# A change to a kernel

A Trainium2 kernel in Tile for eight cores. Each change is traced through the code before it is run; then its result is given, and at the end why.

## The inputs

From the reference program:

~~~python
kernel_name = 'mk_macaron_d2_jaxref_r4_6ea76e'
~~~

The reference program's inputs, by name, type and shape, before any split over the cores:

~~~text
L0_attn_x: bfloat16 [8, 1024, 256]
L0_attn_w_qkv: bfloat16 [256, 768]
L0_attn_w_out: bfloat16 [256, 256]
L0_attn_b_out: bfloat16 [256]
L0_ffn_Wr: bfloat16 [256, 8]
L0_ffn_br: bfloat16 [8]
L0_ffn_W_up: bfloat16 [4, 256, 682]
L0_ffn_b_up: bfloat16 [4, 682]
L0_ffn_W_down: bfloat16 [8, 682, 256]
L0_ffn_b_down: bfloat16 [8, 256]
L1_attn_ln_gamma: bfloat16 [256]
L1_attn_ln_beta: bfloat16 [256]
L1_attn_in_proj_w: bfloat16 [1024, 256]
L1_attn_conv_w: bfloat16 [512, 1, 4]
L1_attn_conv_b: bfloat16 [512]
L1_attn_x_proj_w: bfloat16 [96, 512]
L1_attn_dt_proj_w: bfloat16 [512, 64]
L1_attn_dt_proj_b: bfloat16 [512]
L1_attn_A_log: bfloat16 [512, 16]
L1_attn_D: bfloat16 [512]
L1_attn_out_proj_w: bfloat16 [256, 512]
L1_ffn_W_r: bfloat16 [256, 256]
L1_ffn_W_k: bfloat16 [256, 256]
L1_ffn_W_v: bfloat16 [256, 256]
L1_ffn_mu_r: bfloat16 [256]
L1_ffn_mu_k: bfloat16 [256]
~~~

## The kernel

This version passes the check below.

~~~python
import concourse.bass as bass
from concourse import mybir
from concourse.masks import make_identity
from concourse.kernels.custom_comms.mesh import tile_mesh_allgather_device, tile_mesh_alltoall_device
F = mybir.dt.float32
B = mybir.dt.bfloat16
ALU = mybir.AluOpType
ACT = mybir.ActivationFunctionType
AX = mybir.AxisListType
GROUPS = [list(range(8))]
NT, D, E, FF = 8, 256, 8, 682
BIG = 3.0e38
LIMIT = 3600.0
FT, BT = 52.0, 24.0
KF = [128, 128, 128, 128, 128, 42]
def input_shard_spec():
    return {"L0_attn_x": (("core_a", "core_b", "hbm"), None, None)}
def run(gen):
    for _ in gen:
        pass
class Stream:
    def __init__(self, gen, total):
        self.gen, self.total, self.t, self.done = gen, total, 0.0, False
    def step(self):
        try:
            self.t += next(self.gen)
        except StopIteration:
            self.done = True
def weave(*streams, until=None):
    while True:
        live = [s for s in streams if not s.done]
        if not live or (until is not None and until.done):
            return
        min(live, key=lambda s: s.t / s.total).step()
class K:
    def __init__(self, tc, ins, outs, pools):
        self.tc, self.nc, self.ins, self.outs = tc, tc.nc, ins, outs
        self.cp, self.wp, self.ps, self.dp = pools
    def const(self, shape, dt, name):
        return self.cp.tile(shape, dt, name=name, tag=name)
    def work(self, shape, dt, tag, bufs=2):
        return self.wp.tile(shape, dt, name=tag, tag=tag, bufs=bufs)
    def pconst(self, shape, dt, name):
        return self.pp.tile(shape, dt, name=name, tag=name, bufs=1)
    def pwork(self, shape, dt, tag, bufs=2):
        return self.pp.tile(shape, dt, name=tag, tag=tag, bufs=bufs)
    def mm(self, shape=(128, 512), dt=F, tag="mm"):
        return self.ps.tile(list(shape), dt, name=tag, tag=tag, bufs=2)
    def ring(self, pool, *tags, bufs=1):
        n = [0]
        def alloc(shape=(128, 512), dt=F):
            n[0] += 1
            t = tags[n[0] % len(tags)]
            return pool.tile(list(shape), dt, name=t, tag=t, bufs=bufs)
        return alloc
    def setup(self):
        nc, ins = self.nc, self.ins
        c, pc = self.const, self.pconst
        self.xin = [pc([128, 4, D], B, f"xin{h}") for h in range(2)]
        x = ins["L0_attn_x"]
        for h in range(2):
            nc.sync.dma_start(self.xin[h][:], x[0, 512 * h:512 * h + 512].rearrange("(t p) d -> p t d", p=128))
        self.Wr = c([128, 2, E], B, "Wr")
        nc.sync.dma_start(self.Wr[:], ins["L0_ffn_Wr"].rearrange("(k p) e -> p k e", p=128))
        self.br = c([128, E], B, "br")
        nc.sync.dma_start(self.br[:], ins["L0_ffn_br"][:].unsqueeze(0).to_broadcast([128, E]))
        self.mhalf = c([128, 4], F, "mhalf")
        nc.gpsimd.memset(self.mhalf[:], -0.5)
        self.ident = c([128, 128], B, "ident")
        make_identity(nc, self.ident[:])
        self.ones = c([128, 128], B, "ones")
        nc.gpsimd.memset(self.ones[:], 1.0)
        self.stage = c([128, 128], B, "stage")
        nc.gpsimd.memset(self.stage[:], 0.0)
        bu = ins["L0_ffn_b_up"]
        nc.sync.dma_start(self.stage[0:20, :], bu[:, 0:640].rearrange("g (f p) -> g f p", p=128))
        nc.sync.dma_start(self.stage[20:24, 0:42], bu[:, 640:682])
        self.Wup = []
        for g in range(4):
            w = c([128, 2, 768], B, f"Wup{g}")
            nc.gpsimd.memset(w[:, :, FF:768], 0.0)
            nc.sync.dma_start(w[:, :, 0:FF], ins["L0_ffn_W_up"][g].rearrange("(k p) f -> p k f", p=128))
            self.Wup.append(w)
        self.Wd = c([128, E, 6, D], B, "Wd")
        nc.gpsimd.memset(self.Wd[:, :, 5, :], 0.0)
        for e in range(E):
            nc.sync.dma_start(self.Wd[:, e, 0:5, :], ins["L0_ffn_W_down"][e, 0:640].rearrange("(f p) h -> p f h", p=128))
        nc.sync.dma_start(self.Wd[0:42, :, 5, :], ins["L0_ffn_W_down"][:, 640:682].rearrange("e p h -> p e h"))
        nc.sync.dma_start(self.Wd[42:43, :, 5, :], ins["L0_ffn_b_down"][:, :].unsqueeze(0))
        self.mid5 = []
        for g in range(4):
            t = c([128, 512], B, f"mid{g}5")
            nc.gpsimd.memset(t[:], 0.0)
            nc.gpsimd.memset(t[32:64, :], 1.0)
            self.mid5.append(t)
        self.wqkv = pc([128, 2, 768], B, "wqkv")
        nc.sync.dma_start(self.wqkv[:], ins["L0_attn_w_qkv"].rearrange("(k p) e -> p k e", p=128))
        self.vrow = {}
        r = 24
        for nm, n in (("L1_attn_ln_gamma", 2), ("L1_attn_ln_beta", 2), ("L1_attn_conv_b", 4), ("L1_attn_dt_proj_b", 4),
                      ("L1_attn_D", 4), ("L1_ffn_mu_r", 2), ("L1_ffn_mu_k", 2)):
            self.vrow[nm] = r
            r += n
    def setup_late(self):
        nc, ins = self.nc, self.ins
        c, pc = self.const, self.pconst
        self.stage2 = c([128, 128], B, "stage2")
        nc.gpsimd.memset(self.stage2[:], 0.0)
        for nm, r in self.vrow.items():
            n = ins[nm].shape[0] // 128
            nc.sync.dma_start(self.stage2[r:r + n, :], ins[nm].rearrange("(f p) -> f p", p=128))
        self.wo = pc([128, 2, D], B, "wo")
        nc.sync.dma_start(self.wo[:], ins["L0_attn_w_out"].rearrange("(k p) e -> p k e", p=128))
        self.bo = pc([1, 2, D], B, "bo")
        nc.sync.dma_start(self.bo[:], ins["L0_attn_b_out"][:].unsqueeze(0).unsqueeze(0).to_broadcast([1, 2, D]))
        self.wnat = {}
        for nm, key, nb in (("L1_ffn_W_r", "wr", 2), ("L1_ffn_W_k", "wk", 2), ("L1_ffn_W_v", "wv", 2), ("L1_attn_in_proj_w", "win", 8)):
            t = pc([128, nb, D], B, "nat_" + key)
            nc.sync.dma_start(t[:], ins[nm].rearrange("(b p) d -> p b d", p=128))
            self.wnat[key] = t
        t = pc([128, 2, 512], B, "nat_wout")
        nc.sync.dma_start(t[:], ins["L1_attn_out_proj_w"].rearrange("(b p) d -> p b d", p=128))
        self.wnat["wout"] = t
        t = pc([96, 512], B, "nat_xp")
        nc.sync.dma_start(t[:], ins["L1_attn_x_proj_w"][:, :])
        self.wnat["xp"] = t
        t = pc([128, 4, 64], B, "nat_dtp")
        nc.sync.dma_start(t[:], ins["L1_attn_dt_proj_w"].rearrange("(b p) r -> p b r", p=128))
        self.wnat["dtp"] = t
        self.alog = pc([128, 4, 16], B, "alog")
        nc.sync.dma_start(self.alog[:], ins["L1_attn_A_log"].rearrange("(b p) n -> p b n", p=128))
        self.convw = pc([128, 4, 4], B, "convw")
        nc.sync.dma_start(self.convw[:], ins["L1_attn_conv_w"].rearrange("(b p) o k -> p b (o k)", p=128))
        self.mask = pc([128, 128], B, "cmask")
        nc.gpsimd.memset(self.mask[:], BIG)
        nc.gpsimd.affine_select(self.mask[:], self.mask[:], pattern=[[1, 128]], compare_op=ALU.is_ge, fill=0.0, base=0, channel_multiplier=-1)
        self.mask2 = pc([128, 128], F, "cmask2")
        nc.gpsimd.memset(self.mask2[:], BIG)
        nc.gpsimd.affine_select(self.mask2[:], self.mask2[:], pattern=[[-1, 128]], compare_op=ALU.is_ge, fill=-BIG, base=0, channel_multiplier=1)
        self.nsel = pc([128, 4, 16], B, "nsel")
        nc.gpsimd.memset(self.nsel[:], 0.0)
        for g in range(4):
            for j in range(4):
                nc.gpsimd.memset(self.nsel[32 * j:32 * j + 32, g, 4 * g + j:4 * g + j + 1], 1.0)
    def make_grid(self):
        nc = self.nc
        self.grid = self.const([128, 6, 15], F, "grid")
        g0 = self.grid[:, 0, :]
        nc.gpsimd.iota(g0, [[1, 15]], base=1, channel_multiplier=0, allow_small_or_imprecise_dtypes=True)
        for r in range(5, -1, -1):
            nc.vector.tensor_scalar(self.grid[:, r, :], g0, 16.0 ** -(r + 1), None, ALU.mult)
    def make_vec(self):
        nc = self.nc
        p = self.mm((128, 128), B)
        nc.tensor.transpose(p[:, 0:24], self.stage[0:24, :], self.ident[0:24, 0:24])
        self.bup = self.const([128, 24], F, "bup")
        nc.vector.tensor_copy(self.bup[:], p[:, 0:24])
    def make_vec_late(self):
        nc = self.nc
        p = self.mm((128, 128), B)
        nc.tensor.transpose(p[:, 0:44], self.stage2[0:44, :], self.ident[0:44, 0:44])
        self.vec = self.const([128, 44], F, "vec")
        nc.vector.tensor_copy(self.vec[:], p[:, 0:44])
    def v(self, nm, i):
        r = self.vrow[nm] + i
        return self.vec[:, r:r + 1]
    def setup_attn(self):
        nc, c = self.nc, self.pconst
        self.wq = c([128, 2, 16, 32], B, "wq")
        self.wk = c([128, 2, 16, 32], B, "wk")
        for w, o, s in ((self.wq, 0, 0.25), (self.wk, 256, 1.0)):
            nc.gpsimd.memset(w[:], 0.0)
            for k in range(2):
                nc.vector.tensor_scalar(w[:, k, :, 0:16], self.wqkv[:, k, o:o + 256].rearrange("p (h i) -> p h i", i=16), s, None, ALU.mult)
        self.V = c([128, NT, 16, 32], B, "V")
        nc.gpsimd.memset(self.V[:, :, :, 16:32], 0.0)
        nc.gpsimd.memset(self.V[:, :, :, 16:17], 1.0)
        self.kq = {}
    def tpose(self, dst, srcs, scale=None, eng="v"):
        nc = self.nc
        p = self.mm((128, 512), B)
        off, n = 0, srcs[0].shape[1]
        for s in srcs:
            m = s.shape[0]
            nc.tensor.transpose(p[0:n, off:off + m], s, self.ident[0:m, 0:m])
            off += m
        if scale is None:
            nc.vector.tensor_copy(dst, p[0:n, 0:off])
        else:
            for d_, sc in zip(dst, scale):
                nc.vector.tensor_scalar(d_, p[0:n, 0:off], sc, None, ALU.mult)
    def setup_l1(self):
        nc, c = self.nc, self.const
        om = c([128, 4], F, "om")
        r = self.vrow["L1_ffn_mu_r"]
        nc.vector.tensor_scalar(om[:], self.vec[:, r:r + 4], -1.0, 1.0, ALU.mult, ALU.add)
        self.rk = {}
        for key, o in (("wr", 0), ("wk", 2)):
            cur, prv = c([128, 2, D], B, key + "T"), c([128, 2, D], B, key + "Tp")
            for k in range(2):
                self.tpose((cur[:, k, :], prv[:, k, :]), [self.wnat[key][:, b, 128 * k:128 * k + 128] for b in range(2)],
                           scale=(self.vec[:, r + o + k:r + o + k + 1], om[:, o + k:o + k + 1]))
                yield 1.0
            self.rk[key] = (cur, prv)
        self.wvT = c([128, 2, D], B, "wvT")
        for k in range(2):
            self.tpose((self.wvT[:, k, :],), [self.wnat["wv"][:, b, 128 * k:128 * k + 128] for b in range(2)], scale=(0.25,))
            yield 0.6
        cw = c([128, 4, 4], F, "cw")
        nc.vector.tensor_copy(cw[:], self.convw[:])
        self.WcT = []
        for tap in range(4):
            t = c([128, 2, 512], B, f"WcT{tap}")
            sc = self.pwork([128, 4, D], B, "Yexp", self.ybufs)
            for b in range(4):
                nc.gpsimd.tensor_scalar(sc[:, b, :], self.wnat["win"][:, b, :], cw[:, b, tap:tap + 1], 1.0, ALU.mult, ALU.mult)
            yield 0.5
            for k in range(2):
                self.tpose(t[:, k, :], [sc[:, b, 128 * k:128 * k + 128] for b in range(4)])
                yield 0.6
            self.WcT.append(t)
        self.WzT = c([128, 2, 512], B, "WzT")
        for k in range(2):
            self.tpose(self.WzT[:, k, :], [self.wnat["win"][:, 4 + b, 128 * k:128 * k + 128] for b in range(4)])
            yield 0.6
        self.xpT = c([128, 4, 96], B, "xpT")
        for b in range(4):
            self.tpose(self.xpT[:, b, :], [self.wnat["xp"][:, 128 * b:128 * b + 128]])
            yield 0.6
        self.dtT = c([64, 512], B, "dtT")
        self.tpose(self.dtT[:], [self.wnat["dtp"][:, b, :] for b in range(4)])
        yield 0.6
        self.woT = c([128, 4, D], B, "woT")
        for b in range(4):
            self.tpose(self.woT[:, b, :], [self.wnat["wout"][:, q, 128 * b:128 * b + 128] for q in range(2)])
            yield 0.6
        self.A = c([128, 4, 16], F, "A")
        nc.scalar.activation(self.A[:], self.alog[:], ACT.Exp)
        nc.vector.tensor_scalar(self.A[:], self.A[:], -1.0, None, ALU.mult)
        self.diagD = []
        for b in range(4):
            t = c([128, 128], B, f"diagD{b}")
            nc.vector.tensor_scalar(t[:], self.ident[:], self.v("L1_attn_D", b), None, ALU.mult)
            self.diagD.append(t)
    def stats(self, x, eps=1e-5):
        nc, n = self.nc, x.shape[1]
        mv = self.work([128, 4, 2], F, "mv", 6)
        sts = []
        for i in range(n):
            st = self.work([128, 6], F, "bnst", 4)
            nc.vector.bn_stats(st[:], x[:, i, :])
            sts.append(st)
        for i in range(n):
            nc.vector.bn_aggr(mv[:, i, :], sts[i][:])
        return mv, self.rsqrt(mv[:, 0:n, 1], eps)
    def rsqrt(self, var, eps):
        nc, n = self.nc, var.shape[1]
        ve = self.work([128, 4], F, "ve", 6)
        nc.gpsimd.tensor_scalar(ve[:, 0:n], var, 1.0, eps, ALU.mult, ALU.add)
        rs = self.work([128, 4], F, "rs", 6)
        nc.gpsimd.tensor_tensor(rs[:, 0:n], ve[:, 0:n], self.mhalf[:, 0:n], ALU.pow)
        return rs
    def normT(self, x, dst, ps, evac="v", lag=1.0):
        nc, n = self.nc, x.shape[1]
        mv, rs = self.stats(x)
        yield lag
        xn = self.work([128, 4, D], B, "xn", 3)
        for i in range(n):
            nc.vector.tensor_scalar(xn[:, i, :], x[:, i, :], mv[:, i, 0:1], rs[:, i:i + 1], ALU.subtract, ALU.mult)
        yield 1.0
        yield from self.tposeN(xn, dst, n, ps, evac)
    def tposeN(self, xn, dst, n, ps, evac="v"):
        nc = self.nc
        per = 2 if n <= 2 else 1
        for q in range(0, 2, per):
            p = ps((128, per, 128 * n), B)
            for k in range(per):
                for i in range(n):
                    nc.tensor.transpose(p[:, k, 128 * i:128 * i + 128], xn[:, i, 128 * (q + k):128 * (q + k) + 128], self.ident[:])
            if evac[q % len(evac)] == "a":
                nc.scalar.activation(dst[:, q:q + per, :], p[:], ACT.Copy)
            else:
                nc.vector.tensor_copy(dst[:, q:q + per, :], p[:])
            yield 1.0
    def scores(self, x, S, t0, xnT, ps, evac="av"):
        nc, n = self.nc, x.shape[1]
        yield from self.normT(x, xnT, ps, evac)
        p = ps((128, n, E))
        for i in range(n):
            for k in range(2):
                nc.tensor.matmul(p[:, i, :], xnT[:, k, 128 * i:128 * i + 128], self.Wr[:, k, :], start=(k == 0), stop=(k == 1))
        lg = self.work([128, n, E], F, "slog")
        nc.vector.tensor_tensor(lg[:], p[:], self.br[:].unsqueeze(1).to_broadcast([128, n, E]), ALU.add)
        yield 1.0
        m = self.work([128, n], F, "smax")
        nc.vector.tensor_reduce(m[:], lg[:], AX.X, ALU.max)
        sh = self.work([128, n, E], F, "sshift")
        nc.vector.tensor_tensor(sh[:], lg[:], m[:].unsqueeze(2).to_broadcast([128, n, E]), ALU.subtract)
        ex = self.work([128, n, E], F, "sexp")
        nc.scalar.activation(ex[:], sh[:], ACT.Exp)
        yield 1.0
        sm = self.work([128, n], F, "ssum")
        nc.vector.tensor_reduce(sm[:], ex[:], AX.X, ALU.add)
        rc = self.work([128, n], F, "srec")
        nc.vector.reciprocal(rc[:], sm[:])
        nc.vector.tensor_tensor(S[:, t0:t0 + n, :], ex[:], rc[:].unsqueeze(2).to_broadcast([128, n, E]), ALU.mult)
        yield 1.0
    def up(self, xnT, c, g, f, mid, ps):
        nc = self.nc
        p = ps()
        for k in range(2):
            nc.tensor.matmul(p[:], self.Wup[g][:, k, 128 * f:128 * f + 128], xnT[:, k, :], start=(k == 0), stop=(k == 1))
        if c == 1 and self.mid1 is not None:
            t = self.mid1[g, f]
        else:
            t = self.mid5[g] if f == 5 else self.mp.tile([128, 512], B, name=f"mid{g}{f}", tag=f"mid{g}{f}", bufs=1)
        n = KF[f]
        r = 5 * g + f if f < 5 else 20 + g
        nc.scalar.activation(t[0:n, :], p[0:n, :], ACT.Silu, bias=self.bup[0:n, r:r + 1])
        mid[c, g, f] = t
    def down_psum(self, t, g, mid, ps):
        nc = self.nc
        c, i = divmod(t, 4)
        p = ps()
        for f in range(6):
            nc.tensor.matmul(p[:], mid[c, g, f][:, 128 * i:128 * i + 128], self.Wd[:, 2 * g:2 * g + 2, f, :], start=(f == 0), stop=(f == 5))
            if f == 2:
                yield 0.8
        self.pd = p
    def Ytile(self):
        return self.pwork([128, E, D], B, "Yexp", self.ybufs)
    def down_store(self, Y, t, g, mid, ps, eng="a"):
        nc = self.nc
        yield from self.down_psum(t, g, mid, ps)
        p = self.pd
        dst = Y[:, 2 * g:2 * g + 2, :].rearrange("p e d -> p (e d)")
        if eng == "a":
            nc.scalar.activation(dst, p[:], ACT.Copy)
        else:
            nc.vector.tensor_copy(dst, p[:])
    def moe_early(self, xnT, mid, Y, ts, pu, pd):
        for g in range(5):
            for f in range(6):
                if g < 4:
                    self.up(xnT, 0, g, f, mid, pu)
                    yield 0.6
                if g > 0 and f % 2 == 1 and f // 2 < len(ts):
                    yield from self.down_store(Y[ts[f // 2]], ts[f // 2], g - 1, mid, pd)
                    yield 0.8
    def moe_up1(self, xnT, mid, pu):
        for g in range(4):
            for f in range(6):
                self.up(xnT, 1, g, f, mid, pu)
                yield 0.6
    def combine(self, t, Y, G, x, xo, ps, gated=False, engs="vvavpvap"):
        nc = self.nc
        if not gated:
            dg = self.work([128, E, 128], B, "dg", 2)
            for e in range(E):
                g = G[:, t, e:e + 1]
                if engs[e] == "p":
                    nc.gpsimd.tensor_scalar(dg[:, e, :], self.ident[:], g, 1.0, ALU.mult, ALU.mult)
                elif engs[e] == "a":
                    nc.scalar.activation(dg[:, e, :], self.ident[:], ACT.Copy, scale=g)
                else:
                    nc.vector.tensor_scalar(dg[:, e, :], self.ident[:], g, None, ALU.mult)
            yield 1.0
        p = ps((128, 256))
        for e in range(E):
            nc.tensor.matmul(p[:], self.ident[:] if gated else dg[:, e, :], Y[:, e, :], start=(e == 0), stop=(e == E - 1))
        yield 1.0
        nc.vector.tensor_tensor(xo, x, p[:], ALU.add)
    def down_gate(self, t, mid, G, x, xo, ps):
        nc = self.nc
        for g in range(4):
            yield from self.down_psum(t, g, mid, ps)
            p = self.pd
            for e in range(2):
                nc.vector.scalar_tensor_tensor(xo, p[:, 256 * e:256 * e + 256], G[:, t, 2 * g + e:2 * g + e + 1],
                                               x if g + e == 0 else xo, ALU.mult, ALU.add)
            yield 0.8
    def down_gated(self, Y, t, mid, G, ps):
        nc = self.nc
        for g in range(4):
            yield from self.down_psum(t, g, mid, ps)
            p = self.pd
            for e in range(2):
                nc.scalar.activation(Y[:, 2 * g + e, :], p[:, 256 * e:256 * e + 256], ACT.Copy, scale=G[:, t, 2 * g + e:2 * g + e + 1])
            yield 0.8
    def route(self, S, ps, out):
        nc, tc = self.nc, self.tc
        mine = self.work([128, E, NT], F, "a2a_in", 2)
        nc.vector.tensor_copy(mine[:], S[:].rearrange("p t e -> p e t"))
        sc = self.work([128, 8, NT], F, "a2a_out", 2)
        tile_mesh_alltoall_device(tc, sc[:], mine[:], replica_groups=GROUPS)
        s = sc[:].rearrange("p r t -> p (r t)")
        lo = self.work([128, 1], F, "lo", 2)
        nc.vector.memset(lo[:], 0.0)
        yield 2.6
        for r in range(6):
            cmp = self.work([128, 15, 64], B, "cmp", 1)
            nc.vector.scalar_tensor_tensor(cmp[:], s.unsqueeze(1).to_broadcast([128, 15, 64]), lo[:, 0:1],
                                           self.grid[:, r, :].unsqueeze(2).to_broadcast([128, 15, 64]), ALU.subtract, ALU.is_ge)
            yield 1.4
            p = ps((128, 15, 8))
            for q in range(8):
                nc.tensor.matmul(p[:], self.ones[:], cmp[:, :, 8 * q:8 * q + 8], start=(q == 0), stop=(q == 7))
            cnt = self.work([128, 15], F, "cnt", 2)
            nc.vector.tensor_reduce(cnt[:], p[:], AX.X, ALU.add)
            ge = self.work([128, 15], F, "ge", 2)
            j = self.work([128, 1], F, "jj", 2)
            nc.vector.tensor_scalar(ge[:], cnt[:], 1023.5, None, ALU.is_ge, ALU.add, accum_out=j[:])
            lo2 = self.work([128, 1], F, "lo", 2)
            nc.vector.scalar_tensor_tensor(lo2[:], j[:], 16.0 ** -(r + 1), lo[:], ALU.mult, ALU.add)
            lo = lo2
            yield 1.2
        thr = self.work([128, 8, 1], F, "thr", 2)
        tile_mesh_allgather_device(tc, thr[:], lo[:], "R p f -> S p R f", replica_groups=GROUPS)
        yield 1.2
        m = self.work([128, NT, E], F, "gmask", 2)
        nc.vector.tensor_tensor(m[:], S[:], thr[:].rearrange("p e o -> p (o e)").unsqueeze(1).to_broadcast([128, NT, E]), ALU.is_ge)
        G = self.work([128, NT, E], F, "G", 2)
        nc.vector.scalar_tensor_tensor(G[:], m[:], 0.5, S[:], ALU.mult, ALU.mult)
        out.append(G)
        yield 0.3
    def qkv(self, x, b, ps):
        nc = self.nc
        xnT = self.pwork([128, 2, 256], B, "xnT", 2)
        yield from self.normT(x, xnT[:], ps, "v")
        sq = []
        for g in range(4):
            p = ps((128, 2, 256))
            for a, w in enumerate((self.wq, self.wk)):
                for k in range(2):
                    nc.tensor.matmul(p[:, a, :], w[:, k, 4 * g:4 * g + 4, :], xnT[:, k, :], start=(k == 0), stop=(k == 1))
            t = self.pconst([128, 2, 256], B, f"kq{g}{b}")
            nc.vector.tensor_copy(t[:], p[:])
            self.kq[g, b] = t
            sq.append(self.pwork([128, 512], B, "qksq", 2))
            nc.gpsimd.tensor_tensor(sq[g][:], t[:].rearrange("p a l -> p (a l)"), t[:].rearrange("p a l -> p (a l)"), ALU.mult)
            yield 0.6
        p = ps((128, 2, 256))
        for i in range(2):
            for k in range(2):
                nc.tensor.matmul(p[:, i, :], xnT[:, k, 128 * i:128 * i + 128], self.wqkv[:, k, 512:768], start=(k == 0), stop=(k == 1))
        nc.vector.tensor_copy(self.V[:, 2 * b:2 * b + 2, :, 0:16], p[:].rearrange("p t (h i) -> p t h i", i=16))
        yield 0.6
        p = ps()
        for g in range(4):
            nc.tensor.matmul(p[0:16, :], self.nsel[:, g, :], sq[g][:], start=(g == 0), stop=(g == 3))
        nc.vector.tensor_reduce(self.norm[:, b, :], p[0:16, :].rearrange("p (a l) -> p a l", a=2), AX.X, ALU.max)
        yield 0.6
    def check_range(self, ps):
        nc = self.nc
        m = self.work([16, 2], F, "nmax", 1)
        nc.vector.tensor_reduce(m[:], self.norm[:].rearrange("p b a -> p a b"), AX.X, ALU.max)
        pr = self.work([16, 1], F, "nprod", 1)
        nc.vector.tensor_tensor(pr[:], m[:, 0:1], m[:, 1:2], ALU.mult)
        ok = self.work([16, 1], B, "nok", 1)
        nc.vector.tensor_scalar(ok[:], pr[:], LIMIT, None, ALU.is_le)
        p = ps((1, 1))
        nc.tensor.matmul(p[:], self.ones[0:16, 0:1], ok[:], start=True, stop=True)
        self.flag = self.work([1, 1], mybir.dt.int32, "nflag", 1)
        nc.vector.tensor_scalar(self.flag[:], p[:], 15.5, None, ALU.is_lt)
    def exact_attention(self, x, b, pss, psm, pst):
        nc = self.nc
        nc.sync.dma_start(x, self.backup[b][:])
        ob = self.ob[b] = self.pwork([128, 2, 16, 16], B, "ob", 2)
        for h in range(16):
            g, j = divmod(h, 4)
            r = slice(32 * j, 32 * j + 32)
            for qi in range(2):
                nk = 2 * b + qi + 1
                n = 128 * nk
                s = pss((128, 1024))
                for kt in range(nk):
                    nc.tensor.matmul(s[:, 128 * kt:128 * kt + 128], self.kq[g, b][r, 0, 128 * qi:128 * qi + 128],
                                     self.kq[g, kt // 2][r, 1, 128 * (kt % 2):128 * (kt % 2) + 128], start=True, stop=True)
                sf = self.pwork([128, 1024], F, "Yexp", self.ybufs)
                if nk > 1:
                    nc.vector.tensor_copy(sf[:, 0:n - 128], s[:, 0:n - 128])
                nc.vector.tensor_tensor(sf[:, n - 128:n], s[:, n - 128:n], self.mask2[:], ALU.min)
                nm = self.work([128, 1], F, "xmax", 2)
                nc.vector.tensor_reduce(nm[:], sf[:, 0:n], AX.X, ALU.max)
                nn = self.work([128, 1], F, "xneg", 2)
                nc.vector.tensor_scalar(nn[:], nm[:], -1.0, None, ALU.mult)
                pr = self.pwork([128, 1024], B, "prob", 4)
                den = self.work([128, 1], F, "xden", 2)
                nc.scalar.activation(pr[:, 0:n], sf[:, 0:n], ACT.Exp, bias=nn[:], accum_out=den[:])
                pt = psm((128, 1024), B)
                for kt in range(nk):
                    nc.tensor.transpose(pt[:, 128 * kt:128 * kt + 128], pr[:, 128 * kt:128 * kt + 128], self.ident[:])
                pT = self.pwork([128, 1024], B, "prob", 4)
                nc.vector.tensor_copy(pT[:, 0:n], pt[:, 0:n])
                o = pst((128, 16))
                for kt in range(nk):
                    nc.tensor.matmul(o[:], pT[:, 128 * kt:128 * kt + 128], self.V[:, kt, h, 0:16], start=(kt == 0), stop=(kt == nk - 1))
                rd = self.work([128, 1], F, "xrec", 2)
                nc.vector.reciprocal(rd[:], den[:])
                nc.vector.tensor_scalar(ob[:, qi, h, :], o[:], rd[:], None, ALU.mult)
    def attention(self, b, pss, pso, psm):
        nc = self.nc
        pairs = [(g, kp) for g in range(4) for kp in range(b + 1)]
        st, o = {}, {}
        ob = self.ob[b] = self.pwork([128, 2, 16, 16], B, "ob", 2)
        def qk(u, hp):
            g, kp = u
            s = pss((128, 2, 2, 256))
            for kk in range(2):
                q0 = 128 * kk if kp == b else 0
                for jj in range(2):
                    j = 2 * hp + jj
                    nc.tensor.matmul(s[:, jj, kk, q0:256], self.kq[g, kp][32 * j:32 * j + 32, 1, 128 * kk:128 * kk + 128],
                                     self.kq[g, b][32 * j:32 * j + 32, 0, q0:256], start=True, stop=True)
            st[u, hp] = s
        def expo(u, hp):
            s = st[u, hp]
            pr = self.pwork([128, 2, 2, 256], B, "prob", 4)
            if u[1] < b:
                nc.scalar.activation(pr[:], s[:], ACT.Exp)
            else:
                for kk in range(2):
                    nc.scalar.activation(pr[:, :, kk, 128 * kk:256], s[:, :, kk, 128 * kk:256], ACT.Exp)
                for kk in range(2):
                    d = pr[:, :, kk, 128 * kk:128 * kk + 128]
                    nc.vector.tensor_tensor(d, d, self.mask[:].unsqueeze(1).to_broadcast([128, 2, 128]), ALU.min)
            st[u, hp] = pr
        def pv(u):
            g, kp = u
            if kp == 0:
                o[g] = pso((128, 256))
            for kk in range(2):
                q0 = 128 * kk if kp == b else 0
                for j in range(4):
                    nc.tensor.matmul(o[g][32 * j:32 * j + 32, q0:256], self.V[:, 2 * kp + kk, 4 * g + j, :], st[u, j // 2][:, j % 2, kk, q0:256],
                                     start=(kp == 0 and kk == 0), stop=(kp == b and kk == 1))
            if kp == b:
                of = self.pwork([128, 256], B, "oT", 1)
                nc.vector.tensor_copy(of[:], o[g][:])
                o[g] = of
        def norm(g):
            p = psm((128, 2, 128), B)
            for qi in range(2):
                nc.tensor.transpose(p[:, qi, :], o[g][:, 128 * qi:128 * qi + 128], self.ident[:])
            t = p[:].rearrange("p t (j i) -> p t j i", j=4)
            rc = self.pwork([128, 2, 4], F, "rcp", 2)
            nc.vector.reciprocal(rc[:], t[:, :, :, 16])
            nc.vector.tensor_tensor(ob[:, :, 4 * g:4 * g + 4, :], t[:, :, :, 0:16], rc[:].unsqueeze(3).to_broadcast([128, 2, 4, 16]), ALU.mult)
        qk(pairs[0], 0)
        qk(pairs[0], 1)
        late = None
        for n, u in enumerate(pairs):
            w = 0.9 if u[1] < b else 0.75
            expo(u, 0)
            if n + 1 < len(pairs):
                qk(pairs[n + 1], 0)
            yield w
            expo(u, 1)
            if n + 1 < len(pairs):
                qk(pairs[n + 1], 1)
            if n > 0:
                pv(pairs[n - 1])
                if late is not None:
                    norm(late)
                late = pairs[n - 1][0] if pairs[n - 1][1] == b else None
            yield w
        pv(pairs[-1])
        if late is not None:
            norm(late)
        yield 0.5
        norm(3)
    def out_proj(self, x, b, psm):
        nc = self.nc
        obT = self.pwork([128, 2, 256], B, "obT", 2)
        yield from self.tposeN(self.ob[b][:].rearrange("p t h i -> p t (h i)"), obT[:], 2, psm, "v")
        p = psm((128, 2, 256))
        nc.tensor.matmul(p[:], self.ones[0:1, :], self.bo[:], start=True, stop=False)
        for i in range(2):
            for k in range(2):
                nc.tensor.matmul(p[:, i, :], obT[:, k, 128 * i:128 * i + 128], self.wo[:, k, :], start=False, stop=(i == 1 and k == 1))
        yield 1.0
        nc.vector.tensor_tensor(x, x, p[:], ALU.add)
        yield 1.0
    def rwkv(self, x, out, c, xT, ps, lag=1.0):
        nc = self.nc
        o, L = 256 * c, 256
        yield from self.normT(x, xT[:, :, 1 + o:1 + o + L], ps, "a", lag=lag)
        (kc, kp), (rc, rp) = self.rk["wk"], self.rk["wr"]
        p = ps((128, 2, 256))
        for b in range(2):
            for k in range(2):
                nc.tensor.matmul(p[:, b, :], kc[:, k, 128 * b:128 * b + 128], xT[:, k, 1 + o:1 + o + L], start=(k == 0), stop=False)
                nc.tensor.matmul(p[:, b, :], kp[:, k, 128 * b:128 * b + 128], xT[:, k, o:o + L], start=False, stop=(k == 1))
        yield 1.2
        rl = self.pwork([128, 2, 256], B, "krelu", 1)
        nc.scalar.activation(rl[:], p[:], ACT.Relu)
        ka = self.pwork([128, 2, 256], B, "ksq", 1)
        nc.scalar.activation(ka[:], rl[:], ACT.Square)
        p = ps((128, 2, 256))
        for i in range(2):
            q = o + 128 * i
            for k in range(2):
                nc.tensor.matmul(p[:, i, :], xT[:, k, 1 + q:1 + q + 128], rc[:, k, :], start=(k == 0), stop=False)
                nc.tensor.matmul(p[:, i, :], xT[:, k, q:q + 128], rp[:, k, :], start=False, stop=(k == 1))
        yield 1.5
        th = self.pwork([128, 2, 256], B, "rth", 1)
        nc.scalar.activation(th[:], p[:], ACT.Tanh, scale=0.5)
        p = ps((128, 2, 256))
        for i in range(2):
            for b in range(2):
                nc.tensor.matmul(p[:, i, :], ka[:, b, 128 * i:128 * i + 128], self.wvT[:, b, :], start=(b == 0), stop=(b == 1))
        yield 1.5
        m = self.pwork([128, 2, 256], F, "rm", 1)
        nc.vector.scalar_tensor_tensor(m[:], th[:], 1.0, p[:], ALU.add, ALU.mult)
        nc.gpsimd.tensor_tensor(out, x, m[:], ALU.add)
        yield 2.0
    def prep(self, x, c, hT, ps, s, lag=1.5, pool=False):
        nc = self.nc
        o, L = 256 * c, 256
        mv, rs = self.stats(x)
        yield 1.0
        sm = self.work([128, 4, 2], F, "lnsm", 2)
        v2, rr, c1, c0 = (sm[:, q, :] for q in range(4))
        nc.gpsimd.tensor_tensor(v2, rs[:, 0:2], rs[:, 0:2], ALU.mult)
        nc.gpsimd.tensor_tensor(v2, v2, mv[:, 0:2, 1], ALU.mult)
        rs2 = self.rsqrt(v2, 1e-6)
        nc.gpsimd.tensor_tensor(rr, rs[:, 0:2], rs2[:, 0:2], ALU.mult)
        nc.gpsimd.tensor_scalar(c1, rs[:, 0:2], 1.0, 1.0, ALU.mult, ALU.add)
        nc.gpsimd.tensor_tensor(c0, mv[:, 0:2, 0], rs[:, 0:2], ALU.mult)
        nc.gpsimd.tensor_scalar(c0, c0, -1.0, 0.0, ALU.mult, ALU.add)
        yield 2.0 * lag - 1.0
        hn = self.work([128, 4, D], B, "xn", 3)
        for i in range(2):
            nc.vector.tensor_scalar(hn[:, i, :], x[:, i, :], mv[:, i, 0:1], rr[:, i:i + 1], ALU.subtract, ALU.mult)
        yield 1.0
        for i in range(2):
            nc.gpsimd.tensor_scalar(x[:, i, :], x[:, i, :], c1[:, i:i + 1], c0[:, i:i + 1], ALU.mult, ALU.add)
        p = ps((128, 2, 256), B)
        for k in range(2):
            for i in range(2):
                nc.tensor.transpose(p[:, k, 128 * i:128 * i + 128], hn[:, i, 128 * k:128 * k + 128], self.ident[:])
        yield 1.0
        for k in range(2):
            nc.scalar.activation(hT[:, k, 3 + o:3 + o + L], p[:, k, :], ACT.Identity, scale=self.v("L1_attn_ln_gamma", k), bias=self.v("L1_attn_ln_beta", k))
        yield 1.0
        z = self.pwork([128, 4, 256], B, "z", 1)
        for q in range(2):
            p = ps((128, 2, 256))
            for bb in range(2):
                b = 2 * q + bb
                for k in range(2):
                    nc.tensor.matmul(p[:, bb, :], self.WzT[:, k, 128 * b:128 * b + 128], hT[:, k, o + 3:o + 3 + L], start=(k == 0), stop=(k == 1))
            yield 1.0
            nc.scalar.activation(z[:, 2 * q:2 * q + 2, :], p[:], ACT.Copy)
        pu = []
        for q in range(2):
            p = ps((128, 2, 256))
            for bb in range(2):
                b, n = 2 * q + bb, 0
                for tap in range(4):
                    for k in range(2):
                        nc.tensor.matmul(p[:, bb, :], self.WcT[tap][:, k, 128 * b:128 * b + 128], hT[:, k, o + tap:o + tap + L], start=(n == 0), stop=(n == 7))
                        n += 1
                yield 1.2
            pu.append(p)
        uc = self.pwork([128, 4, 256], B, "uc", 1)
        for b in range(4):
            nc.scalar.activation(uc[:, b, :], pu[b // 2][:, b % 2, :], ACT.Silu, bias=self.v("L1_attn_conv_b", b))
        sz = self.pwork([128, 4, 256], B, "sz", 2)
        nc.scalar.activation(sz[:], z[:], ACT.Silu)
        yield 4.0
        p = ps()
        for b in range(4):
            nc.tensor.matmul(p[0:96, 0:L], self.xpT[:, b, :], uc[:, b, :], start=(b == 0), stop=(b == 3))
        p2 = ps((128, 2, 16))
        for i in range(2):
            for b in range(4):
                nc.tensor.matmul(p2[:, i, :], uc[:, b, 128 * i:128 * i + 128], self.xpT[:, b, 64:80], start=(b == 0), stop=(b == 3))
        yield 1.0
        xd = self.pwork([96, 256], B, "xd", 2)
        nc.scalar.activation(xd[:], p[0:96, 0:L], ACT.Copy)
        bt = self.pwork([128, 2, 16], B, "Bt", 2)
        nc.scalar.activation(bt[:], p2[:], ACT.Copy)
        cd = self.dp.tile([16, 256], B, name="cdram", tag="cdram", bufs=2)
        nc.sync.dma_start(cd[:], xd[80:96, :])
        crep = []
        for q in range(4):
            crep.append(self.pwork([128, 4, 256], B, "Crep", 5))
            nc.sync.dma_start(crep[q][:], cd[4 * q:4 * q + 4, :].unsqueeze(0).to_broadcast([128, 4, L]))
        yield 1.0
        pd = []
        for q in range(2):
            p = ps((128, 2, 256))
            for bb in range(2):
                b = 2 * q + bb
                nc.tensor.matmul(p[:, bb, :], self.dtT[:, 128 * b:128 * b + 128], xd[0:64, :], start=True, stop=True)
            pd.append(p)
        yield 1.0
        delta = self.pwork([128, 4, 256], F, "delta", 2)
        for b in range(4):
            nc.scalar.activation(delta[:, b, :], pd[b // 2][:, b % 2, :], ACT.Softplus, bias=self.v("L1_attn_dt_proj_b", b))
        yield 2.8
        u = self.pwork([128, 4, 256], B, "du", 1)
        for q in range(2):
            (nc.gpsimd if q or pool else nc.vector).tensor_tensor(u[:, 2 * q:2 * q + 2, :], delta[:, 2 * q:2 * q + 2, :], uc[:, 2 * q:2 * q + 2, :], ALU.mult)
        yield 2.0 if not pool else 4.0
        pt = ps((128, 2, 512), B)
        for b in range(4):
            for i in range(2):
                nc.tensor.transpose(pt[:, i, 128 * b:128 * b + 128], u[:, b, 128 * i:128 * i + 128], self.ident[:])
        uT = self.pwork([128, 2, 512], B, "uT", 2)
        nc.scalar.activation(uT[:], pt[:], ACT.Copy)
        yield 1.0
        s.update(uc=uc, sz=sz, crep=crep, bt=bt, delta=delta, uT=uT)
    def scan_state(self, s):
        nc = self.nc
        L = 256
        s["last"] = self.pwork([128, 16, 4], F, "hlast", 2)
        steps = [(n, b) for n in range(16) for b in range(4)]
        dBs, pbs, dAs, hs = {}, {}, {}, {}
        def diag(q):
            t = self.pwork([128, 2, 128, 4], B, "dB", 3)
            for i in range(2):
                nc.vector.tensor_tensor(t[:, i], self.identr[:], s["bt"][:, i, 4 * q:4 * q + 4].unsqueeze(1).to_broadcast([128, 128, 4]), ALU.mult)
            dBs[q] = t
        def drive(n, q):
            p = self.pq.tile([128, 2, 256], F, name="pb", tag="pb", bufs=3)
            for bb in range(2):
                b = 2 * q + bb
                for i in range(2):
                    nc.tensor.matmul(p[:, bb, 128 * i:128 * i + 128], s["uT"][:, i, 128 * b:128 * b + 128], dBs[n // 4][:, i, :, n % 4], start=True, stop=True)
                pbs[n, b] = p[:, bb, :]
        def decay(k):
            n, b = steps[k]
            a = self.pwork([128, 256], F, "dA", 10)
            nc.scalar.activation(a[:], s["delta"][:, b, :], ACT.Exp, scale=self.A[:, b, n:n + 1])
            dAs[n, b] = a
        def accum(n):
            if n == 0:
                s["y"] = [self.pq.tile([128, 2, 256], F, name=f"y{q}", tag=f"y{q}", bufs=1) for q in range(2)]
                for b in range(4):
                    nc.tensor.matmul(s["y"][b // 2][:, b % 2, :], self.diagD[b][:], s["uc"][:, b, :], start=(b % 2 == 0), stop=False)
            for q in range(2):
                nc.tensor.matmul(s["y"][q][:].rearrange("p a l -> p (a l)"), self.ident[:], hs[n][:, 2 * q:2 * q + 2, :].rearrange("p a l -> p (a l)"), start=False, stop=(n == 15))
        def close(n, keep):
            if keep:
                nc.gpsimd.tensor_copy(s["last"][:, n, :], hs[n][:, :, L - 1])
            nc.gpsimd.tensor_tensor(hs[n][:], hs[n][:], s["crep"][n // 4][:, n % 4, :].unsqueeze(1).to_broadcast([128, 4, L]), ALU.mult)
        def step(k, prev):
            n, b = steps[k]
            if b == 0:
                hs[n] = self.pwork([128, 4, 256], B, "h", 4)
            nc.vector.tensor_tensor_scan(hs[n][:, b, :], dAs[n, b][:], pbs[n, b], 0.0 if prev is None else prev[:, n, b:b + 1], ALU.mult, ALU.add)
        return dict(diag=diag, drive=drive, decay=decay, accum=accum, close=close, step=step)
    def scan(self, ss, c):
        AHEAD = 8
        e = ss[c]["em"]
        prev = ss[c - 1]["last"] if c else None
        more = c + 1 < len(ss)
        if c == 0:
            e["diag"](0)
            for k in range(AHEAD):
                e["decay"](k)
            e["drive"](0, 0)
            e["drive"](0, 1)
        for k in range(64):
            n, b = divmod(k, 4)
            if k + AHEAD < 64:
                e["decay"](k + AHEAD)
            elif more:
                nx = ss[c + 1].get("em") or ss[c + 1].setdefault("em", self.scan_state(ss[c + 1]))
                nx["decay"](k + AHEAD - 64)
            if k in (6, 22, 38):
                e["diag"]((k + 10) // 16)
            if k == 57 and more:
                nx["diag"](0)
            if b % 2 == 0:
                if b == 2 and n > 1:
                    e["accum"](n - 2)
                if n < 15:
                    e["drive"](n + 1, b // 2)
                elif more:
                    nx["drive"](0, b // 2)
            e["step"](k, prev)
            if b == 0 and n > 0:
                e["close"](n - 1, more)
            if c and k == 1:
                ss[c - 1]["em"]["close"](15, True)
            if c and k == 4:
                ss[c - 1]["em"]["accum"](14)
                ss[c - 1]["em"]["accum"](15)
            if c and k == 7:
                self.gate(ss[c - 1])
            yield 0.75
        if not more:
            e["close"](15, False)
            e["accum"](14)
            e["accum"](15)
    def gate(self, s):
        nc = self.nc
        s["y3"] = self.pwork([128, 4, 256], B, "z", 1)
        for q in range(2):
            nc.vector.tensor_tensor(s["y3"][:, 2 * q:2 * q + 2, :], s["sz"][:, 2 * q:2 * q + 2, :], s["y"][q][:], ALU.mult)
    def finish(self, s, x, ps):
        nc = self.nc
        p = ps((128, 2, 256))
        for i in range(2):
            for b in range(4):
                nc.tensor.matmul(p[:, i, :], s["y3"][:, b, 128 * i:128 * i + 128], self.woT[:, b, :], start=(b == 0), stop=(b == 3))
        yield 1.0
        nc.vector.tensor_tensor(x, x, p[:], ALU.add)
        yield 1.0
    def send(self, fin, t0, nt):
        nc = self.nc
        ev = self.pwork([128, 8, 2 * D], B, "every", 1)
        tile_mesh_allgather_device(self.tc, ev[:], fin[:].rearrange("p t d -> p (t d)"), "R p f -> S p R f", replica_groups=GROUPS)
        yield 1.0
        for i in range(nt):
            o = 128 * (t0 + i)
            nc.sync.dma_start(self.outs[0][:, o:o + 128, :].rearrange("r p d -> p r d"), ev[:, :, D * i:D * i + D])
ORDERED = {mybir.EngineType.Activation, mybir.EngineType.PE, mybir.EngineType.DVE, mybir.EngineType.Pool}
def kernel(tc, ins, outs):
    nc = tc.nc
    with tc.sbuf_pool(name="const", bufs=1) as cp, tc.sbuf_pool(name="work", bufs=2) as wp, \
            tc.psum_pool(name="ps", bufs=2) as ps, tc.tile_pool(name="dram", bufs=2, space=bass.MemoryType.DRAM) as dp, \
            tc.sbuf_pool(name="mid", bufs=1) as mp, tc.manual_schedule(engines=ORDERED):
        k = K(tc, ins, outs, (cp, wp, ps, dp))
        k.mp = mp
        X = [cp.tile([128, 2, D], F, name=f"X{t}", tag=f"X{t}")[:] for t in range(4)]
        with tc.sbuf_pool(name="ph1", bufs=1) as k.pp, tc.psum_pool(name="psA", bufs=2) as pacc:
            accs = k.ring(pacc, "acc0", "acc1")
            acc, oacc, tl = accs, k.ring(pacc, "acc0"), k.ring(pacc, "acc1")
            psu = tc.psum_pool(name="psU", bufs=1, reuse_waits="tile")
            uring = k.ring(psu.__enter__(), "u0", "u1", "u2", "u3")
            k.ybufs = 2
            k.setup()
            S = k.work([128, NT, E], F, "S", 2)
            xm = [k.work([128, 2, 512], B, "xm", 2)[:] for c in range(2)]
            weave(Stream(k.scores(k.xin[0][:], S, 0, xm[0], k.mm), 1), Stream(k.scores(k.xin[1][:], S, 4, xm[1], acc), 1))
            k.make_grid()
            k.make_vec()
            mid, G = {}, []
            Y = {t: k.Ytile() for t in range(2)}
            k.setup_late()
            route = Stream(k.route(S, k.mm, G), 1)
            route.step()
            k.setup_attn()
            k.mid1 = {(g, f): k.pconst([128, 512], B, f"mid1{g}{f}") for g in range(4) for f in range(6)}
            for g in range(4):
                nc.gpsimd.memset(k.mid1[g, 5][:], 0.0)
                nc.gpsimd.memset(k.mid1[g, 5][32:64, :], 1.0)
            def bulk():
                yield from k.moe_early(xm[0], mid, Y, range(2), uring, acc)
                k.early_done = True
                yield from k.moe_up1(xm[1], mid, uring)
            bulk = Stream(bulk(), 1)
            k.early_done = False
            weave(route, bulk, until=route)
            while not k.early_done:
                bulk.step()
            G = G[0]
            def xi(t):
                return k.xin[t // 4][:, t % 4, :]
            def xo(t):
                return X[t // 2][:, t % 2, :]
            S2 = k.work([128, NT, E], F, "S", 2)
            xm2 = []
            k.ob = {}
            k.norm = k.const([16, 4, 2], F, "qknorm")
            k.backup = {}
            def tail(b, ps, evac="v", first=True):
                if first:
                    k.backup[b] = dp.tile([128, 2, D], F, name=f"backup{b}", tag=f"backup{b}", bufs=1)
                    nc.sync.dma_start(k.backup[b][:], X[b])
                yield from k.out_proj(X[b], b, ps)
                if b % 2 == 0 and first:
                    xm2.append(k.work([128, 2, 512], B, "xm", 2)[:])
                yield from k.scores(X[b], S2, 2 * b, xm2[b // 2][:, :, 256 * (b % 2):256 * (b % 2) + 256], ps, evac)
            def gates(ts):
                for t in ts:
                    yield from k.down_gate(t, mid, G, xi(t), xo(t), k.mm)
            def start():
                for t in range(2):
                    yield from k.combine(t, Y[t], G, xi(t), xo(t), acc, engs="vvvpvvvp")
                yield from k.qkv(X[0], 0, acc)
            bulk.t, bulk.total = 0.0, 14.0
            weave(bulk, Stream(start(), 12.0))
            psu.__exit__(None, None, None)
            pss = tc.psum_pool(name="psS", bufs=2, reuse_waits="tile")
            pq = pss.__enter__()
            s2 = k.ring(pq, "s2", bufs=2)
            def ahead(b):
                if b < 3:
                    yield from gates((2 * b + 2, 2 * b + 3))
                    yield from k.qkv(X[b + 1], b + 1, k.mm)
                else:
                    k.make_vec_late()
                    yield from k.setup_l1()
            for b in range(4):
                side = [Stream(ahead(b), 19.0 if b < 3 else 20.0)]
                if b > 0:
                    side.append(Stream(tail(b - 1, tl), 9.0))
                weave(Stream(k.attention(b, s2, oacc, k.mm if b == 3 else tl), 6.0 + 7.2 * b), *side)
            k.check_range(k.mm)
            unsafe = nc.values_load(k.flag[:], min_val=0, max_val=1)
            run(tail(3, tl, "a"))
            with tc.If(unsafe != 0):
                for b in range(4):
                    k.exact_attention(X[b], b, s2, k.mm, oacc)
                    run(tail(b, tl, first=False))
            pss.__exit__(None, None, None)
        with tc.sbuf_pool(name="ph2", bufs=1) as k.pp, tc.psum_pool(name="psB", bufs=1, reuse_waits="tile") as k.pq:
            m2, yr, pbr = k.ring(k.pq, "m2"), k.ring(k.pq, "y0", "y1"), k.ring(k.pq, "pb", bufs=3)
            mid, G = {}, []
            k.mid1, k.ybufs = None, 4
            Y = {t: k.Ytile() for t in range(2)}
            route = Stream(k.route(S2, yr, G), 1)
            early = Stream(k.moe_early(xm2[0], mid, Y, range(2), k.mm, pbr), 1)
            route.step()
            xT1 = k.pconst([128, 2, 1 + 1024], B, "xT1")
            hT = k.pconst([128, 2, 3 + 1024], B, "hT")
            nc.gpsimd.memset(xT1[:, :, 0:1], 0.0)
            nc.gpsimd.memset(hT[:, :, 0:3], 0.0)
            weave(route, early)
            G = G[0]
            chunks = [dict() for _ in range(4)]
            def front(c, ps, engs):
                for t in (2 * c, 2 * c + 1):
                    yield from k.combine(t, Y[t], G, xo(t), xo(t), ps, gated=t > 1, engs=engs)
                yield from k.rwkv(X[c], X[c], c, xT1, ps, lag=1.5 if c == 0 else 3.5)
                yield from k.prep(X[c], c, hT, ps, chunks[c], lag=1.5 if c == 0 else 3.0, pool=c > 0)
            def back(c):
                if c < 3:
                    yield 5.0
                fin = k.pwork([128, 2, D], B, "fin", 1)
                pr = m2
                yield from k.finish(chunks[c], X[c], pr)
                yield from k.rwkv(X[c], fin[:], c, xT1, pr, lag=3.5 if c < 3 else 1.5)
                yield from k.send(fin, 2 * c, 2)
            def downs(ts, ps):
                for t in ts:
                    Y[t] = k.Ytile()
                    yield from k.down_gated(Y[t], t, mid, G, ps)
            def rest():
                yield from downs((2, 3), yr)
                yield from k.moe_up1(xm2[1], mid, k.mm)
            weave(Stream(front(0, pbr, "vvpavvpa"), 39.3), Stream(rest(), 27.0))
            k.identr = k.pconst([128, 128, 4], B, "identr")
            nc.gpsimd.tensor_copy(k.identr[:], k.ident[:].unsqueeze(2).to_broadcast([128, 128, 4]))
            chunks[0]["em"] = k.scan_state(chunks[0])
            for c in range(4):
                main = Stream(k.scan(chunks, c), 64 * 0.75)
                side = []
                if c < 3:
                    side.append(Stream(front(c + 1, k.mm, "vpavpvap"), FT))
                def other(c=c):
                    if c > 0:
                        yield from back(c - 1)
                    if c < 2:
                        yield from downs((2 * c + 4, 2 * c + 5), m2)
                side.append(Stream(other(), (14.0, 35.0, 26.0, 26.0)[c]))
                weave(main, *side)
            k.gate(chunks[3])
            run(back(3))
~~~

## The check

Each version is built for the chip and then run in the instruction-level simulator with its race detector on. The run must end, and the outputs must be finite and agree with the reference within bounds. A version can fail by a data race, a semaphore race, a deadlock, NaN or inf, wrong values, a read of memory that it has not written, or a refusal by the build. The simulator fills memory that was never written with NaN and refuses most reads of bytes that still belong to an earlier tile. Tile gives a tile its slot at its first write; tiles of one tag take their slots in the order in which the code first writes them, while other ready work may be reordered; a deadlock over slots is found when the kernel is built.

## Change 1, to the kernel above

~~~diff
--- before.py
+++ after.py
@@ -427,7 +427,7 @@
         nc = self.nc
         xnT = self.pwork([128, 2, 256], B, "xnT", 2)
         yield from self.normT(x, xnT[:], ps, "v")
-        sq = []
+        sq = self.sq[b] = self.pwork([128, 4, 512], B, "Yexp", self.ybufs)
         for g in range(4):
             p = ps((128, 2, 256))
             for a, w in enumerate((self.wq, self.wk)):
@@ -436,8 +436,8 @@
             t = self.pconst([128, 2, 256], B, f"kq{g}{b}")
             nc.vector.tensor_copy(t[:], p[:])
             self.kq[g, b] = t
-            sq.append(self.pwork([128, 512], B, "qksq", 2))
-            nc.gpsimd.tensor_tensor(sq[g][:], t[:].rearrange("p a l -> p (a l)"), t[:].rearrange("p a l -> p (a l)"), ALU.mult)
+            eng = nc.vector if g == 3 else nc.gpsimd
+            eng.tensor_tensor(sq[:, g, :], t[:].rearrange("p a l -> p (a l)"), t[:].rearrange("p a l -> p (a l)"), ALU.mult)
             yield 0.6
         p = ps((128, 2, 256))
         for i in range(2):
@@ -445,11 +445,12 @@
                 nc.tensor.matmul(p[:, i, :], xnT[:, k, 128 * i:128 * i + 128], self.wqkv[:, k, 512:768], start=(k == 0), stop=(k == 1))
         nc.vector.tensor_copy(self.V[:, 2 * b:2 * b + 2, :, 0:16], p[:].rearrange("p t (h i) -> p t h i", i=16))
         yield 0.6
+    def norms(self, b, ps):
+        nc = self.nc
         p = ps()
         for g in range(4):
-            nc.tensor.matmul(p[0:16, :], self.nsel[:, g, :], sq[g][:], start=(g == 0), stop=(g == 3))
+            nc.tensor.matmul(p[0:16, :], self.nsel[:, g, :], self.sq[b][:, g, :], start=(g == 0), stop=(g == 3))
         nc.vector.tensor_reduce(self.norm[:, b, :], p[0:16, :].rearrange("p (a l) -> p a l", a=2), AX.X, ALU.max)
-        yield 0.6
     def check_range(self, ps):
         nc = self.nc
         m = self.work([16, 2], F, "nmax", 1)
@@ -535,7 +536,7 @@
                     nc.tensor.matmul(o[g][32 * j:32 * j + 32, q0:256], self.V[:, 2 * kp + kk, 4 * g + j, :], st[u, j // 2][:, j % 2, kk, q0:256],
                                      start=(kp == 0 and kk == 0), stop=(kp == b and kk == 1))
             if kp == b:
-                of = self.pwork([128, 256], B, "oT", 1)
+                of = self.pwork([128, 256], B, "oT", 2)
                 nc.vector.tensor_copy(of[:], o[g][:])
                 o[g] = of
         def norm(g):
@@ -552,18 +553,20 @@
         for n, u in enumerate(pairs):
             w = 0.9 if u[1] < b else 0.75
             expo(u, 0)
-            if n + 1 < len(pairs):
-                qk(pairs[n + 1], 0)
-            yield w
-            expo(u, 1)
-            if n + 1 < len(pairs):
-                qk(pairs[n + 1], 1)
             if n > 0:
                 pv(pairs[n - 1])
                 if late is not None:
                     norm(late)
                 late = pairs[n - 1][0] if pairs[n - 1][1] == b else None
             yield w
+            if n + 1 < len(pairs):
+                qk(pairs[n + 1], 0)
+            expo(u, 1)
+            if n == 2:
+                self.norms(b, psm)
+            yield w
+            if n + 1 < len(pairs):
+                qk(pairs[n + 1], 1)
         pv(pairs[-1])
         if late is not None:
             norm(late)
@@ -578,9 +581,8 @@
         for i in range(2):
             for k in range(2):
                 nc.tensor.matmul(p[:, i, :], obT[:, k, 128 * i:128 * i + 128], self.wo[:, k, :], start=False, stop=(i == 1 and k == 1))
-        yield 1.0
         nc.vector.tensor_tensor(x, x, p[:], ALU.add)
-        yield 1.0
+        yield 2.0
     def rwkv(self, x, out, c, xT, ps, lag=1.0):
         nc = self.nc
         o, L = 256 * c, 256
@@ -865,7 +867,7 @@
                 return X[t // 2][:, t % 2, :]
             S2 = k.work([128, NT, E], F, "S", 2)
             xm2 = []
-            k.ob = {}
+            k.ob, k.sq = {}, {}
             k.norm = k.const([16, 4, 2], F, "qknorm")
             k.backup = {}
             def tail(b, ps, evac="v", first=True):
~~~

### Trace

1. The hunks in order.
 - `qkv`: `sq` becomes one tile `[128, 4, 512]` bf16 under tag `Yexp` (`ybufs` = 2 in phase 1), stored in `self.sq[b]`. Tag `qksq` disappears.
 - `qkv`: the square for g == 3 moves from Pool to DVE and writes `sq[:, 3, :]`.
 - New `norms(b, ps)`: the four `nsel` matmuls and the max reduction leave `qkv`.
 - `pv`: tag `oT` goes from one to two buffers.
 - `attention` loop: `pv`/`norm` move before the first yield, each `qk` moves one place later, and `norms(b, psm)` is called at n == 2.
 - `out_proj`: the add into `x` joins its matmuls without a yield between.
 - Setup: `k.sq = {}` next to `k.ob`.

2. Size and names of `Yexp`. Y is 8·256·2 = 4096 B per partition. The new `sq` is 4·512·2 = 4096 B, and `sf` in `exact_attention` is 1024·4 = 4096 B. The tag does not grow. `qksq` gave back 2·1024 B and `oT` takes 512 B more, so phase 1 shrinks by 1536 B. `k.sq` is set before `start()` first runs `qkv`, and `k.norm` exists before any `norms` call.

3. Do the two `Yexp` slots rotate without a cycle? The first writes in order are Y0, Y1, sq0, sq1, sq2, sq3, then four `sc` tiles from `setup_l1`.
 - sq0 takes Y0's slot. `start()` runs `combine` for t = 0 and 1 before `qkv(X[0], 0, acc)`, so Y0's and Y1's last reads on PE are already issued.
 - sq1 is written in `ahead(0)` and takes Y1's slot, which is also free.
 - sq2 is written in `ahead(1)` and needs `norms(0)`. That call is in `attention(0)`, whose weave ends before `ahead(1)` starts.
 - sq3 is written in `ahead(2)` and needs `norms(1)`, in `attention(1)`, likewise over.
 - `sc` for tap 0 needs `norms(2)`, finished in the weave for b = 2.
 - `sc` for tap 1 takes sq3's slot if `norms(3)`, which is in the same weave, comes before it. This one needs the numbers.

4. Could tap 1's Pool writes and PE transposes precede `norms(3)` in program order? That alone would be no cycle: tap 0's `sc` gives its slot back once its own PE transposes have read it. In `setup_l1` the yields before tap 1 are four of 1.0, two of 0.6, then 0.5 + 0.6 + 0.6, which gives 6.9. Its stream total is 20.0, so tap 1 starts at 0.345. In `attention(3)`, pairs n = 0, 1, 2 have kp = 0, 1, 2 < 3, so w = 0.9. `norms` runs in the sixth step, after five yields, at t = 4.5 of 6.0 + 21.6 = 27.6, or 0.163. `min(live, ...)` picks the smaller ratio, so `norms(3)` is emitted well before tap 1. No cycle forms, and no tile is replaced before its reader is traced.

5. Is `norms(b)` called for every b, after its inputs? `pairs` has 4(b+1) entries: 4, 8, 12, 16. So n == 2 occurs each time, even for b = 0. All four `sq[:, g, :]` are written in `qkv(b)`: in `start()` for b = 0, in `ahead(b-1)` otherwise, and both weaves are complete. `nsel` comes from `setup_late`. All four columns of `self.norm` are therefore filled before `check_range`, which follows the b loop.

6. The square on DVE: both operands are the same SBUF bf16 tile `t` from partition 0, with output at partition 0, so no quadrant mismatch arises. Pool writes slices 0 to 2 and DVE slice 3. Does DVE's write also respect the old owner of the slot? Tile tracks accesses and generates the semaphores. By order too, the last readers of each old owner sit on PE before the `qkv` projection matmuls that produce `t` for g = 3, and DVE's own `tensor_copy` of that projection precedes the square. PE completes matmuls in program order, as the Trainium skill's TensorE page states. The write is legal and ordered.

7. PSUM for `norms`. For b < 3 `psm` is `tl`, tag `acc1`, one buffer; for b = 3 it is `k.mm`, two buffers. `p = ps()` is 512 fp32, one bank. The group runs g = 0 with `start`, g = 3 with `stop`, with no other matmul between, as the code has no yield there. The Trainium skill's PSUM page says a starting matmul clears the bits of its bank and written quadrants; nothing else is open in that bank.

8. Can `acc1` with one buffer deadlock now that `attention` also calls `norms` on it? It would if a holder yielded between its matmuls and its DVE read: PE would wait for a DVE read queued behind a DVE instruction that needs PE. The users in `tail` are:
 - `tposeN`: transposes then the evacuation before its yield.
 - `scores`: matmuls then the `tensor_tensor` before its yield.
 - `out_proj`: the add `nc.vector.tensor_tensor(x, x, p[:], ALU.add)` now follows its matmuls at once.

 In `attention`, `norm` and `norms` contain no yield. Every use of `acc1` is whole within a step, so the change removes that kind of hold. With b = 3, `setup_l1` uses `mm` in the same whole-step manner through `tpose`. For b < 3 `down_gate` does hold an `mm` tile over a yield, but `ahead` is the only stream using `mm` there.

9. The loop, score tiles (`s2`, two slots). The prologue writes (0,0) and (0,1). In trip n: `expo(u,0)` reads (n,0); after the yield `qk(n+1,0)` takes its slot; `expo(u,1)` reads (n,1); after the second yield `qk(n+1,1)` takes that one. Each slot's reader is emitted before the new writer. The last trip issues no `qk`. Within an `s` tile, jj selects a 2 KiB bank (2·256 fp32), so the two row tiles of one call write different banks.

10. `prob`, four slots: `expo(n,0)` reuses (n-2,0), last read by `pv(n-2)` in trip n-1, already emitted. `expo(n,1)` reuses (n-2,1) likewise. `pv(n-1)` reads `st[u, 0]` and `st[u, 1]`, both replaced by `pr` in trip n-1.

11. `acc0` and `oT`. For b = 0, trip 1 runs `pv(0)` and sets late = 0; trip 2 runs `pv(1)` then `norm(0)`; trip 3 runs `pv(2)` then `norm(1)`, late = 2; the end runs `pv(3)`, `norm(2)`, `norm(3)`. Two `oT` tiles are live between `pv(n-1)` and `norm(late)`, now fitting two slots. `o[g]` leaves `acc0` by the copy in `pv` before the next group's first matmul. For b = 3, group 0 ends at n = 3, `pv(3)` falls in trip 4, `norm(0)` in trip 5. The final group closes with `norm(3)`. All four groups are normalised once.

12. `out_proj` timing: yields 1.0 + 1.0 become 2.0, so the totals agree. `x` is updated before `scores` reads it, and `backup` is issued earlier in `tail`, a dependence Tile orders. Inside the `If`, `sf` takes `Yexp` after the `sc` tiles; no `sq` is read there.

13. Weighing: no operand is illegal, nothing is read unwritten, arithmetic is unchanged, and no slot cycle shows. The riskiest new access is tap 1's `sc` reusing sq3's slot; it is closed by `if n == 2: self.norms(b, psm)`, emitted at ratio 0.163 against 0.345. The forecast is a pass.

Verdict before the run: it passes the check (chance of passing: 90 in 100).

### Result

The version passed the check.

## Why change 1 passed

A near version deadlocked:

~~~text
concourse.bass_interp.DeadlockException: Deadlock detected!
Tile acc1_1752 (needed by I-1753, InstMatmult from kernel.py::452) is waiting for a slot of tag 'acc1' (without tag= or offset=, a tile's tag is its name) of pool 'psA' (bufs=1); all of that tag's slots are held by acc1_1697.
If the tiles on a line above must be live at the same time, raise bufs= for their tag or give some of them another tag.
Core 0, ins I-1754, InstMatmult from kernel.py::452 deadlocked waiting for instruction I-1753, InstMatmult from kernel.py::452 to start in instruction I-1754
[cut]
~~~

From that version to this one:

~~~diff
--- before.py
+++ after.py
@@ -582,7 +582,6 @@
             for k in range(2):
                 nc.tensor.matmul(p[:, i, :], obT[:, k, 128 * i:128 * i + 128], self.wo[:, k, :], start=False, stop=(i == 1 and k == 1))
-        yield 1.0
         nc.vector.tensor_tensor(x, x, p[:], ALU.add)
-        yield 1.0
+        yield 2.0
     def rwkv(self, x, out, c, xT, ps, lag=1.0):
         nc = self.nc
~~~

The change passes because no `acc1` tile now stays open across a yield while `attention` can ask for the same slot. `tl` gives `out_proj`, `norm` and `norms` one buffer of that tag for b < 3, and PE and DVE keep the traced order (`manual_schedule(engines=ORDERED)`).

The near version differs only in `out_proj`: it has `yield 1.0` between the matmuls and `nc.vector.tensor_tensor(x, x, p[:], ALU.add)`, and `yield 1.0` instead of `yield 2.0` after the add. For b = 2, `tail(1, tl)` emits the matmuls at 1.0/9.0 = 0.111 and would emit the add at 2.0/9.0 = 0.222. `attention(2)` reaches `norms` after 0.9·4 + 0.75 = 4.35 of 20.4, or 0.213, so between them. The `nsel` matmul then waits for the slot. The slot waits for the add, which follows the reduce of `norms` on DVE, which waits for that matmul.

The message fits: counting from the hunk headers, its matmul is the `nsel` one. It names `acc1_1697` as holder. In that weave `out_proj`'s `p` is the only `acc1` tile held across a yield, so it is the holder.

The deciding rule comes from the code and the message: where PE and DVE keep the traced order, a one-buffer PSUM tile must be evacuated before another stream's use of its tag is traced, if the evacuation would follow on DVE a read that waits for that use. In the original kernel the split `out_proj` was safe because the `nsel` matmuls drew from `k.mm` for b ≥ 1, and `norm` on `tl` came after the add at 0.222: at 5.85/13.2 = 0.443 for b = 1 and at 7.8/20.4 = 0.382 for b = 2.

On a chip. No chip run of this version is shown, and a pass in the simulator leaves that open.

The trace in hindsight. Step 8 decided it: it saw that `out_proj` now evacuates "at once" and that this removes the hold over a yield. It did not compute the collision (0.213 against 0.222 for b = 2).

False in step 8: "Every use of `acc1` is whole within a step". `combine` has a `yield 1.0` between its matmuls and its add, and `down_psum` yields at f == 2, both on the `acc` ring, which alternates `acc0` and `acc1`. Those run before the attention weaves, so the conclusion stands there.

Step 13 ranked the `Yexp` slot as the riskiest access; the near run failed on `acc1` instead. The pass settles the doubts about a deadlock over the `Yexp`, `prob` and `oT` slots, which is found when the kernel is built.

To carry over. When new work is placed on a one-buffer PSUM tag shared by woven streams, compare each stream's step ratio to see whether another stream holds that tag across a yield between its matmuls and its evacuation.
